# A change to a kernel

A Trainium2 kernel in raw Bass. Each change is traced through the code before it is run; then its result is given, and at the end why.

## The inputs

From the reference program:

~~~python
kernel_name = 'mk_adj_preln_d1_adj_r2_cc79fe'
_drawn_inputs = setup_inputs
def setup_inputs(seed: int=0):
    np.random.seed(seed)
    _w = jnp.asarray
    def _rec_inputs():
        import jax
        import jax.numpy as jnp
        _gk = jax.random.key(seed)
        x = -0.0002928 + 1 * jax.random.normal(jax.random.fold_in(_gk, 1), (64, 128, 128), jnp.float32)
        _a = jax.random.bernoulli(jax.random.fold_in(_gk, 2), 0.0625, (64, 128, 128))
        adj = _a.astype(jnp.int32)
        return (x, adj)
    x, adj = _rec_inputs()
    def _L0_gnn_setup():
        import jax, jax.numpy as jnp
        import numpy as np
        OUT = 128
        NUM_LAYERS = 3
        def _gru_cell(inp, h, w_ih, w_hh, b_ih, b_hh):
            gi = inp @ w_ih.T + b_ih
            gh = h @ w_hh.T + b_hh
            i_r, i_z, i_n = jnp.split(gi, 3, axis=-1)
            h_r, h_z, h_n = jnp.split(gh, 3, axis=-1)
            r = jax.nn.sigmoid(i_r + h_r)
            z = jax.nn.sigmoid(i_z + h_z)
            n = jnp.tanh(i_n + r * h_n)
            return (1.0 - z) * n + z * h
        key = jax.random.key(seed)
        ks = jax.random.split(key, 8)
        B, N, D = (32, 256, 128)
        x = jax.random.normal(ks[0], (B, N, D), dtype=jnp.float32)
        adj = jax.random.randint(ks[1], (B, N, N), 0, 2, dtype=jnp.int32)
        s = 1.0 / np.sqrt(OUT)
        weight = jax.random.uniform(ks[2], (NUM_LAYERS, OUT, OUT), jnp.float32, -s, s)
        w_ih = jax.random.uniform(ks[3], (3 * OUT, OUT), jnp.float32, -s, s)
        w_hh = jax.random.uniform(ks[4], (3 * OUT, OUT), jnp.float32, -s, s)
        b_ih = jax.random.uniform(ks[5], (3 * OUT,), jnp.float32, -s, s)
        b_hh = jax.random.uniform(ks[6], (3 * OUT,), jnp.float32, -s, s)
        return {'x': x, 'adj': adj, 'weight': weight, 'w_ih': w_ih, 'w_hh': w_hh, 'b_ih': b_ih, 'b_hh': b_hh}
    _L0_gnn_all = _L0_gnn_setup()
    _L0_gnn_in = {k: v for k, v in _L0_gnn_all.items() if k in ('weight', 'w_ih', 'w_hh', 'b_ih', 'b_hh')}
    del _L0_gnn_all
    return {'x': x, 'adj': adj, 'L0_gnn_weight': _L0_gnn_in['weight'], 'L0_gnn_w_ih': _L0_gnn_in['w_ih'], 'L0_gnn_w_hh': _L0_gnn_in['w_hh'], 'L0_gnn_b_ih': _L0_gnn_in['b_ih'], 'L0_gnn_b_hh': _L0_gnn_in['b_hh']}
def setup_inputs(seed=0):
    import zlib
    import numpy as np
    out = dict(_drawn_inputs(seed))
    spreads = {}
    factors = {}
    for name, (base, spread) in spreads.items():
        noise = np.random.default_rng([zlib.crc32(name.encode()), seed]).standard_normal(out[name].shape)
        drawn = base * np.exp(spread * noise) if base else spread * noise
        out[name] = jnp.asarray(drawn.astype(out[name].dtype))
    for name, factor in factors.items():
        out[name] = (out[name] * factor).astype(out[name].dtype)
    return out
~~~

## The kernel

This version passes the check below. Parts that the changes do not touch are left out, as marked.

~~~python
from contextlib import ExitStack
import concourse.bass as bass
from concourse import mybir
def gnn_residual_kernel(nc, x, adj, weight, w_ih, w_hh, b_ih, b_hh, out):
    f32, f32r, i32 = mybir.dt.float32, mybir.dt.float32r, mybir.dt.int32
    ALU = mybir.AluOpType
    ACT = mybir.ActivationFunctionType
    B, N, D = x.shape
    L = weight.shape[0]
    P = 128
    assert N == P and D == P and L == 3
    PER = 4
    COLS = PER * N
    GROUPS = B // PER
    EPS = 1e-5
    order = [(0, 0), (0, 1), (0, 2), (1, 0), (1, 1), (0, 3), (2, 0), (1, 2), (2, 1)]
    for i in range(4, GROUPS - 2):
        order += [(l, i - l) for l in range(L)]
    F = GROUPS - 1
    order += [(0, F - 1), (1, F - 2), (0, F), (2, F - 3), (1, F - 1), (1, F), (2, F - 2), (2, F - 1), (2, F)]
    STEPS = len(order)
    at = {s: n for n, s in enumerate(order)}
    assert STEPS == L * GROUPS
    def transpose_slot(n):
        l, g = order[n]
        made = at[(l - 1, g)] if l else max(g - 3, -2)
        return max(n - 2, made + 2)
    def aggregate_slot(n):
        return max(transpose_slot(n) if order[n][0] else 0, n - 1)
    FIRST = 3 * L + 2
    RING = 3
    PERIOD = 2 * L
    ROUNDS = (STEPS - 10 - FIRST) // PERIOD
    AFTER = FIRST + ROUNDS * PERIOD
    LAST = STEPS + 2
# ... lines 36 to 39 left out
    with ctx:
        def sb(name, shape, dt=f32):
            return ctx.enter_context(nc.sbuf_tensor(name, shape, dt))
        def sem(name):
            return ctx.enter_context(nc.semaphore(name))
        def layer_sems(name):
            return [sem(f"{name}_{l}") for l in range(L)]
        x_all = sb("x_all", [P, B * D])
        mask_all = sb("mask_all", [P, B * N])
        adj_raw = [sb(f"adj_raw{p}", [P, PER, N], i32) for p in range(2)]
        out_rows = [sb(f"out_rows{p}", [P, PER, D]) for p in range(2)]
        ident = sb("ident", [P, P])
        w_nat = sb("w_nat", [P, L, P])
        wih_nat = sb("wih_nat", [P, 3, P])
        whh_nat = sb("whh_nat", [P, 3, P])
# ... lines 55 to 58 left out
        whh_hi = sb("whh_hi", [P, 3 * P], f32r)
        whh_lo = sb("whh_lo", [P, 3 * P], f32r)
# ... lines 61 to 83 left out
        def bank(name):
            return ctx.enter_context(nc.psum_tensor(name, [P, COLS], f32))
        ps_t = [bank("ps_t0"), bank("ps_t1")]
        ps_out, ps_g, ps_hn, ps_r, ps_in, ps_z = (bank(f"ps_{b}") for b in ("out", "g", "hn", "r", "in", "z"))
        ps_whhT, ps_wihT, ps_wT, ps_v = ps_hn, ps_r, ps_in, [ps_z, ps_out, ps_out]
        x_loaded = [sem(f"x_loaded{p}") for p in range(2)]
        adj_loaded = [sem(f"adj_loaded{p}") for p in range(2)]
        stored = [sem(f"stored{p}") for p in range(2)]
        w_loaded, wih_loaded, whh_loaded, b_loaded = sem("w_loaded"), sem("wih_loaded"), sem("whh_loaded"), sem("b_loaded")
        ident_zero, ident_ready, power_ready = sem("ident_zero"), sem("ident_ready"), sem("power_ready")
        wT_made, wihT_made, whhT_made, v_made = sem("wT_made"), sem("wihT_made"), sem("whhT_made"), sem("v_made")
        wT_ready, wihT_ready, bias_ready = sem("wT_ready"), sem("wihT_ready"), sem("bias_ready")
        weights_hi, weights_lo = sem("weights_hi"), sem("weights_lo")
        bn_done, stats_done, var_done, rstd_done = sem("bn_done"), sem("stats_done"), sem("var_done"), sem("rstd_done")
        mean_negated = sem("mean_negated")
        centred, relu_done, mask_done, h0_done = sem("centred"), sem("relu_done"), sem("mask_done"), sem("h0_done")
        transposed = layer_sems("transposed")
        nat_done = layer_sems("nat_done")
        h_hi_done, h_lo_done = layer_sems("h_hi_done"), layer_sems("h_lo_done")
        aggregated = layer_sems("aggregated")
        g_hi_done, g_lo_done = layer_sems("g_hi_done"), layer_sems("g_lo_done")
        hn_made, r_made, in_made, z_made = (layer_sems(s) for s in ("hn_made", "r_made", "in_made", "z_made"))
        r_done, z_done, rh_done, pre_done = (layer_sems(s) for s in ("r_done", "z_done", "rh_done", "pre_done"))
        n_done, diff_done, zd_done, h_done = (layer_sems(s) for s in ("n_done", "diff_done", "zd_done", "h_done"))
        out_transposed, out_ready = sem("out_transposed"), sem("out_ready")
        class Step:
            def __init__(self, n, it):
                self.n, self.l, self.g0 = n, *order[n]
                self.it = it
                self.g = self.g0 + 2 * it
                self.parity = self.g0 % 2
                self.pair = self.g0 // 2 + it
                self.in_loop = not isinstance(it, int)
                self.ring = n % RING
            def user(self):
                return [Step(self.n - RING, self.it)] if self.n >= RING else []
            def before(self):
                return Step(self.n - 1, self.it) if self.n else None
        def prepared(s, it, stage, when):
            def time(n):
                if n == s:
                    return "own"
                return "early" if stage == "transpose" and aggregate_slot(n) == s else "late"
            slot_of = transpose_slot if stage == "transpose" else aggregate_slot
            return [Step(n, it) for n in range(max(s - 3, 0), min(s + 6, STEPS)) if slot_of(n) == s and time(n) == when]
        def transposed_before(st):
            return Step(st.n - 2, st.it) if st.n >= 2 else None
        def first_steps(s, it, lead, done):
            n = s + lead
            return [Step(n, it)] if n < STEPS and order[n][0] == 0 and order[n][1] >= done else []
        def run_slots(eng, slot):
            for s in range(FIRST):
                slot(s, 0)
            with eng.Fori(0, ROUNDS) as it:
                for s in range(FIRST, FIRST + PERIOD):
                    slot(s, it)
            for s in range(AFTER, LAST):
                slot(s, 0)
        SPARE = [(1, 2), (2, GROUPS - 1)]
        def state(l, st):
            return h_spare if (l, st.g0) in SPARE and not st.in_loop else h[l][st.parity]
        def gates(s, it):
            return [Step(s, it)] if 0 <= s < STEPS else []
        def soon(st):
            return not st.in_loop and any(n.l == st.l + 1 and n.g0 == st.g0 for n in prepared(st.n + 2, 0, "transpose", "early"))
        FINAL = Step(STEPS - 1, 0)
        HALVES = [slice(k * COLS // 2, (k + 1) * COLS // 2) for k in range(2)]
        Z_BANKS, OUT_BANKS = [ps_z, ps_g], [ps_hn, ps_in]
        V_MADE = {0: 1, 3: 2}
        V_TAKEN = {2: 1, 4: 2}
        EARLY = [Step(at[(0, g)], 0) for g in range(3)]
        block = ctx.enter_context(nc.Block())
        @block.sync
        def _(sp):
            def load(g, p):
                sp.dma_start(x_all[:, bass.ts(g, COLS)].rearrange("n (b d) -> n b d", d=D),
                             x_v[:, bass.ts(g, PER), :]).then_inc(x_loaded[p], 16)
                sp.dma_start(adj_raw[p][:, :, :], adj_v[:, bass.ts(g, PER), :]).then_inc(adj_loaded[p], 16)
            def load_after(g, p):
                sp.wait_ge(stats_done, g + 1)
                sp.wait_ge(mask_done, g + 1)
                load(g + 2, p)
            def store(g, p):
                sp.wait_ge(out_ready, g + 1)
                sp.dma_start(out_v[:, bass.ts(g, PER), :], out_rows[p][:, :, :]).then_inc(stored[p], 16)
            STORES_BEHIND = 4
            for p in range(2):
                load(p, p)
            with nc.allow_non_contiguous_dma(reason="columns of biases"):
                sp.dma_start(bi[:, :], b_ih.rearrange("(c p) -> p c", p=P)).then_inc(b_loaded, 16)
                sp.dma_start(bh[:, :], b_hh.rearrange("(c p) -> p c", p=P)).then_inc(b_loaded, 16)
            for g in range(STORES_BEHIND):
                load_after(g, g % 2)
            with sp.Fori(0, (GROUPS - 2 - STORES_BEHIND) // 2) as it:
                for p in range(2):
                    load_after(2 * it + (STORES_BEHIND + p), p)
                    store(2 * it + p, p)
            for g in range(GROUPS - 2 - STORES_BEHIND, GROUPS - 1):
                store(g, g % 2)
            for k in range(2):
                graphs = slice(k * PER // 2, (k + 1) * PER // 2)
                sp.wait_ge(out_ready, GROUPS + k)
                sp.dma_start(out_v[:, (GROUPS - 1) * PER + graphs.start:(GROUPS - 1) * PER + graphs.stop, :],
                             out_rows[1][:, graphs, :]).then_inc(stored[1], 16)
            sp.wait_ge(stored[0], 16 * (GROUPS // 2))
            sp.wait_ge(stored[1], 16 * (GROUPS // 2 + 1))
        @block.gpsimd
        def _(pool):
            pool.memset(ident[:, :], 0.0).then_inc(ident_zero, 1)
            pool.memset(half_power[:, :], -0.5).then_inc(power_ready, 1)
            pool.wait_ge(ident_zero, 1)
            pool.affine_select(out=ident[:, :], in_=ident[:, :], compare_op=ALU.not_equal, fill=1.0, base=0,
                               pattern=[[-1, P]], channel_multiplier=1).then_inc(ident_ready, 1)
            pool.wait_ge(power_ready, 1)
            def inverse_deviation(st):
                pool.wait_ge(var_done, st.g + 1)
                pool.tensor_tensor(rstd[st.parity][:, :], var_eps[st.parity][:, :], half_power[:, :], ALU.pow) \
                    .then_inc(rstd_done, 1)
            def first_state(st):
                pool.wait_ge(h_lo_done[0], st.g + 1)
                if st.g0 >= 2 or st.in_loop:
                    pool.wait_ge(diff_done[0], st.g - 1)
                pool.tensor_tensor(h[0][st.parity][:, :], h_hi[0][st.parity][:, :].bitcast(f32),
                                   h_lo[0][st.parity][:, :].bitcast(f32), ALU.add).then_inc(h0_done, 1)
            def difference(st):
                pool.wait_ge(n_done[st.l], st.g + 1)
                if st.l == 0:
                    pool.wait_ge(h0_done, st.g + 1)
                for last in st.user():
                    pool.wait_ge(h_done[last.l], last.g + 1)
                pool.tensor_tensor(zd[st.ring][:, :], state(st.l, st)[:, :], n_sb[st.ring][:, :], ALU.subtract) \
                    .then_inc(diff_done[st.l], 1)
            def update(st):
                pool.wait_ge(z_done[st.l], st.g + 1)
                pool.wait_ge(diff_done[st.l], st.g + 1)
                pool.tensor_tensor(zd[st.ring][:, :], z_sb[st.ring][:, :], zd[st.ring][:, :], ALU.mult) \
                    .then_inc(zd_done[st.l], 1)
            def state_lo(st):
                pool.wait_ge(h_hi_done[st.l + 1], st.g + 1)
                pool.tensor_tensor(h_lo[st.l + 1][st.parity][:, :], state(st.l + 1, st)[:, :],
                                   h_hi[st.l + 1][st.parity][:, :].bitcast(f32), ALU.subtract) \
                    .then_inc(h_lo_done[st.l + 1], 1)
            def slot(s, it):
                if s == 0:
                    for st in EARLY:
                        inverse_deviation(st)
                for st in gates(s - 1, it):
                    if st.n != FINAL.n:
                        difference(st)
                        update(st)
                for st in gates(s - 2, it):
                    if st.l < L - 1:
                        state_lo(st)
                for when in ("own", "early", "late"):
                    for st in prepared(s, it, "transpose", when):
                        if st.l == 0:
                            first_state(st)
                for st in first_steps(s, it, 4, 3):
                    inverse_deviation(st)
            run_slots(pool, slot)
        @block.scalar
        def _(act):
            act.dma_start(w_nat[:, :, :], weight.rearrange("l d e -> d l e")).then_inc(w_loaded, 16)
            act.dma_start(wih_nat[:, :, :], w_ih.rearrange("(c p) e -> p c e", p=P)).then_inc(wih_loaded, 16)
            act.dma_start(whh_nat[:, :, :], w_hh.rearrange("(c p) e -> p c e", p=P)).then_inc(whh_loaded, 16)
            act.wait_ge(power_ready, 1)
            act.activation(warm[:, :], half_power[:, :], ACT.Sigmoid)
            act.wait_ge(wT_made, 1)
            act.copy(wT[:, :, :].rearrange("p l d -> p (l d)"), ps_wT[:, 0:L * P]).then_inc(wT_ready, 1)
            act.wait_ge(wihT_made, 1)
            act.copy(wihT[:, :], ps_wihT[:, 0:3 * P]).then_inc(wihT_ready, 1)
            act.wait_ge(whhT_made, 1)
            act.copy(whh_hi[:, :], ps_whhT[:, 0:3 * P]).then_inc(weights_hi, 1)
            def v_part_hi(l):
                act.wait_ge(v_made, l + 1)
                act.copy(v_hi[l][:, :], ps_v[l][:, 0:3 * P]).then_inc(weights_hi, 1)
            def centre(st):
                act.wait_ge(mean_negated, st.g)
                if st.g0 >= 2:
                    act.wait_ge(aggregated[0], st.g - 1)
                    act.wait_ge(transposed[0], st.g - 1)
                for b in range(PER):
                    ins = act.activation(relu_nat[st.parity][:, b * D:(b + 1) * D],
                                         x_all[:, st.g * COLS + b * D:st.g * COLS + (b + 1) * D], ACT.Relu,
                                         bias=minus_mean[st.parity][:, b:b + 1])
                ins.then_inc(centred, 1)
            def take_transposed(st):
                act.wait_ge(transposed[st.l], st.g + 1)
                if st.l == 0:
                    if st.g0 >= 2 or st.in_loop:
                        act.wait_ge(z_made[0], st.g - 1)
                        act.wait_ge(h0_done, st.g - 1)
                    act.copy(h_hi[0][st.parity][:, :], ps_t[st.n % 2][:, :]).then_inc(h_hi_done[0], 1)
                else:
                    for last in st.user():
                        act.wait_ge(aggregated[last.l], last.g + 1)
                    act.copy(nat[st.ring][:, :], ps_t[st.n % 2][:, :]).then_inc(nat_done[st.l], 1)
            def aggregate_hi(st):
                act.wait_ge(aggregated[st.l], st.g + 1)
                for last in st.user():
                    act.wait_ge(z_made[last.l], last.g + 1)
                act.copy(g_hi[st.ring][:, :], ps_g[:, :]).then_inc(g_hi_done[st.l], 1)
            def reset_gate(st):
                act.wait_ge(r_made[st.l], st.g + 1)
                for last in st.user():
                    act.wait_ge(rh_done[last.l], last.g + 1)
                act.activation(r_sb[st.ring][:, :], ps_r[:, :], ACT.Sigmoid, bias=b_rz[:, 0:1]).then_inc(r_done[st.l], 1)
            def update_gate(st):
                act.wait_ge(z_made[st.l], st.g + 1)
                for last in st.user():
                    act.wait_ge(zd_done[last.l], last.g + 1)
                act.activation(z_sb[st.ring][:, :], ps_z[:, :], ACT.Sigmoid, bias=b_rz[:, 1:2]).then_inc(z_done[st.l], 1)
            def final_update_gate(st):
                for k, cols in enumerate(HALVES):
                    act.wait_ge(z_made[st.l], st.g + 1 + k)
                    act.activation(z_sb[st.ring][:, cols], Z_BANKS[k][:, cols], ACT.Sigmoid, bias=b_rz[:, 1:2]) \
                        .then_inc(z_done[st.l], 1)
            def candidate(st):
                act.wait_ge(pre_done[st.l], st.g + 1)
                for last in st.user():
                    act.wait_ge(h_done[last.l], last.g + 1)
                act.activation(n_sb[st.ring][:, :], rh[st.ring][:, :], ACT.Tanh, bias=bi[:, 2:3]).then_inc(n_done[st.l], 1)
            def state_hi(st):
                act.wait_ge(h_done[st.l], st.g + 1)
                if st.g0 >= 2 or st.in_loop:
                    act.wait_ge(z_made[st.l + 1], st.g - 1)
                act.copy(h_hi[st.l + 1][st.parity][:, :], state(st.l + 1, st)[:, :]).then_inc(h_hi_done[st.l + 1], 1)
            def slot(s, it):
                for when in ("own", "early"):
                    for st in prepared(s, it, "transpose", when):
                        if s or when == "own":
                            take_transposed(st)
                for st in gates(s - 2, it):
                    if soon(st):
                        state_hi(st)
                for st in gates(s - 1, it):
                    if st.n == FINAL.n:
                        final_update_gate(st)
                    else:
                        update_gate(st)
                for st in prepared(s, it, "aggregate", "own"):
                    aggregate_hi(st)
                if s == 0:
                    v_part_hi(0)
                    centre(EARLY[1])
                    act.wait_ge(bias_ready, 1)
                for st in gates(s, it):
                    reset_gate(st)
                if s == 0:
                    for st in prepared(s, it, "transpose", "early"):
                        take_transposed(st)
                for st in prepared(s, it, "aggregate", "late"):
                    aggregate_hi(st)
                if s == 0:
                    centre(EARLY[2])
                for st in prepared(s, it, "transpose", "late"):
                    take_transposed(st)
                for st in gates(s, it):
                    candidate(st)
                for st in gates(s - 1, it):
                    if st.l < L - 1 and not soon(st):
                        state_hi(st)
                if s in V_TAKEN:
                    v_part_hi(V_TAKEN[s])
            run_slots(act, slot)
        @block.vector
        def _(dve):
            def row_statistics(st):
                dve.wait_ge(x_loaded[st.parity], 16 * (st.pair + 1))
                for b in range(PER):
                    ins = dve.bn_stats(stats[st.parity][:, b, :], x_all[:, bass.ds(st.g * COLS + b * D, D)])
                ins.then_inc(bn_done, 1)
            def mask(st):
                dve.wait_ge(adj_loaded[st.parity], 16 * (st.pair + 1))
                if st.in_loop:
                    dve.wait_ge(bn_done, st.g + 1)
                dve.tensor_scalar(mask_all[:, bass.ts(st.g, COLS)],
                                  adj_raw[st.parity][:, :, :].rearrange("s b t -> s (b t)"),
                                  0, None, ALU.not_equal).then_inc(mask_done, 1)
            def aggregate_statistics(st):
                if not st.in_loop:
                    dve.wait_ge(bn_done, st.g + 1)
                for b in range(PER):
                    ins = dve.bn_aggr(mean_var[st.parity][:, b, :], stats[st.parity][:, b, :])
                ins.then_inc(stats_done, 1)
                dve.wait_ge(stats_done, st.g + 1)
                dve.tensor_scalar(var_eps[st.parity][:, :], mean_var[st.parity][:, :, 1], EPS, None, ALU.add) \
                    .then_inc(var_done, 1)
            def negate_mean(st):
                dve.tensor_scalar(minus_mean[st.parity][:, :], mean_var[st.parity][:, :, 0], -1.0, None, ALU.mult) \
                    .then_inc(mean_negated, 1)
            def centre(st):
                if st.g0 >= 2 or st.in_loop:
                    dve.wait_ge(aggregated[0], st.g - 1)
                    dve.wait_ge(transposed[0], st.g - 1)
                for b in range(PER):
                    ins = dve.tensor_scalar(relu_nat[st.parity][:, b * D:(b + 1) * D],
                                            x_all[:, bass.ds(st.g * COLS + b * D, D)],
                                            mean_var[st.parity][:, b, 0:1], 0.0, ALU.subtract, ALU.max)
                ins.then_inc(centred, 1)
            def scale(st):
                rows = relu_nat[st.parity][:, :].rearrange("n (b d) -> n b d", d=D)
                dve.wait_ge(centred, st.g + 1)
                dve.wait_ge(rstd_done, st.g + 1)
                dve.tensor_tensor(rows, rows, rstd[st.parity][:, :].unsqueeze(2).broadcast_to([P, PER, D]), ALU.mult) \
                    .then_inc(relu_done, 1)
            def first_state_lo(st):
                dve.wait_ge(h_hi_done[0], st.g + 1)
                if st.g0 >= 2 or st.in_loop:
                    dve.wait_ge(h0_done, st.g - 1)
                dve.tensor_tensor(h_lo[0][st.parity][:, :], ps_t[st.n % 2][:, :], h_hi[0][st.parity][:, :].bitcast(f32),
                                  ALU.subtract).then_inc(h_lo_done[0], 1)
            def aggregate_lo(st):
                dve.wait_ge(g_hi_done[st.l], st.g + 1)
                dve.tensor_tensor(g_lo[st.ring][:, :], ps_g[:, :], g_hi[st.ring][:, :].bitcast(f32), ALU.subtract) \
                    .then_inc(g_lo_done[st.l], 1)
            def reset_product(st):
                dve.wait_ge(hn_made[st.l], st.g + 1)
                dve.wait_ge(r_done[st.l], st.g + 1)
                for last in st.user():
                    dve.wait_ge(n_done[last.l], last.g + 1)
                dve.scalar_tensor_tensor(out=rh[st.ring][:, :], in0=ps_hn[:, :], scalar=bh[:, 2:3], in1=r_sb[st.ring][:, :],
                                         op0=ALU.add, op1=ALU.mult).then_inc(rh_done[st.l], 1)
            def candidate_input(st):
                dve.wait_ge(in_made[st.l], st.g + 1)
                dve.wait_ge(rh_done[st.l], st.g + 1)
                dve.tensor_tensor(rh[st.ring][:, :], ps_in[:, :], rh[st.ring][:, :], ALU.add).then_inc(pre_done[st.l], 1)
            def new_state(st):
                dve.wait_ge(zd_done[st.l], st.g + 1)
# ... lines 413 to 416 left out
            def final_new_state(st):
                dve.wait_ge(n_done[st.l], st.g + 1)
                dve.tensor_tensor(zd[st.ring][:, :], state(st.l, st)[:, :], n_sb[st.ring][:, :], ALU.subtract) \
                    .then_inc(diff_done[st.l], 1)
                dve.wait_ge(diff_done[st.l], st.g + 1)
                for k, cols in enumerate(HALVES):
                    dve.wait_ge(z_done[st.l], st.g + 1 + k)
                    dve.tensor_tensor(zd[st.ring][:, cols], z_sb[st.ring][:, cols], zd[st.ring][:, cols], ALU.mult) \
                        .then_inc(zd_done[st.l], 1)
                    dve.wait_ge(zd_done[st.l], st.g + 1 + k)
                    dve.tensor_tensor(h[L][st.parity][:, cols], n_sb[st.ring][:, cols], zd[st.ring][:, cols], ALU.add) \
                        .then_inc(h_done[st.l], 1)
            def final_residual(st):
                dve.wait_ge(stored[st.parity], 16 * st.pair)
                rows = out_rows[st.parity][:, :, :].rearrange("n b d -> n (b d)")
                for k, cols in enumerate(HALVES):
                    dve.wait_ge(out_transposed, st.g + 1 + k)
                    dve.tensor_tensor(rows[:, cols], OUT_BANKS[k][:, cols],
                                      x_all[:, st.g * COLS + cols.start:st.g * COLS + cols.stop], ALU.add) \
                        .then_inc(out_ready, 1)
            def residual(st):
                dve.wait_ge(out_transposed, st.g + 1)
                if st.g0 >= 2 or st.in_loop:
                    dve.wait_ge(stored[st.parity], 16 * st.pair)
                dve.tensor_tensor(out_rows[st.parity][:, :, :].rearrange("n b d -> n (b d)"), ps_out[:, :],
                                  x_all[:, bass.ts(st.g, COLS)], ALU.add).then_inc(out_ready, 1)
            row_statistics(EARLY[0])
            aggregate_statistics(EARLY[0])
            centre(EARLY[0])
            mask(EARLY[0])
            scale(EARLY[0])
            row_statistics(EARLY[1])
            aggregate_statistics(EARLY[1])
            negate_mean(EARLY[1])
            def v_part_lo(l):
                dve.wait_ge(weights_hi, l + 2)
                dve.tensor_tensor(v_lo[l][:, :], ps_v[l][:, 0:3 * P], v_hi[l][:, :].bitcast(f32), ALU.subtract) \
                    .then_inc(weights_lo, 1)
            def slot(s, it):
                def first_states_lo(when):
                    for st in prepared(s, it, "transpose", when):
                        if st.l == 0:
                            first_state_lo(st)
                if s == 0:
                    dve.wait_ge(weights_hi, 1)
                    dve.tensor_tensor(whh_lo[:, :], ps_whhT[:, 0:3 * P], whh_hi[:, :].bitcast(f32), ALU.subtract) \
                        .then_inc(weights_lo, 1)
                first_states_lo("own")
                for st in prepared(s, it, "aggregate", "own"):
                    aggregate_lo(st)
                if s == 0:
                    v_part_lo(0)
                    dve.wait_ge(b_loaded, 32)
                    dve.tensor_tensor(b_rz[:, :], bi[:, 0:2], bh[:, 0:2], ALU.add).then_inc(bias_ready, 1)
                    scale(EARLY[1])
                    mask(EARLY[1])
                    row_statistics(EARLY[2])
                for st in first_steps(s, it, 4, 3):
                    row_statistics(st)
                    mask(st)
                    aggregate_statistics(st)
                for st in first_steps(s, it, 3, 3):
                    centre(st)
                    scale(st)
                if s == FINAL.n:
                    residual(Step(s - 2, it))
                for st in gates(s, it):
                    reset_product(st)
                first_states_lo("early")
                if s == 0:
                    aggregate_statistics(EARLY[2])
                    negate_mean(EARLY[2])
                    mask(EARLY[2])
                hurry = [st for st in gates(s - 1, it) if soon(st)]
                if hurry:
                    candidate_input(Step(s, it))
                    new_state(hurry[0])
                for st in prepared(s, it, "aggregate", "late"):
                    aggregate_lo(st)
                if not hurry:
                    for st in gates(s, it):
                        candidate_input(st)
                if s == 0:
                    scale(EARLY[2])
                first_states_lo("late")
                for st in gates(s - 1, it):
                    if st.n == FINAL.n:
                        final_new_state(st)
                    elif not soon(st):
                        new_state(st)
                for st in gates(s - 2, it):
                    if st.n == FINAL.n:
                        final_residual(st)
                    elif st.l == L - 1 and s != FINAL.n:
                        residual(st)
                if s in V_TAKEN:
                    v_part_lo(V_TAKEN[s])
            run_slots(dve, slot)
        @block.tensor
        def _(pe):
            def transpose4(dst, src):
                for b in range(PER):
                    ins = pe.transpose(dst[:, b * P:(b + 1) * P], src[:, b * P:(b + 1) * P], ident[:, :])
                return ins
            def transpose_state(st):
                if st.l == 0:
                    src = relu_nat[st.parity]
                    pe.wait_ge(relu_done, st.g + 1)
                else:
                    src = state(st.l, st)
# ... lines 527 to 529 left out
                    pe.wait_ge(h_lo_done[0], last.g + 1)
                elif last:
                    pe.wait_ge(nat_done[last.l], last.g + 1)
                transpose4(ps_t[st.n % 2], src).then_inc(transposed[st.l], 1)
            def transpose_out(st):
                pe.wait_ge(h_done[L - 1], st.g + 1)
                if st.g0 or st.in_loop:
                    pe.wait_ge(out_ready, st.g)
                transpose4(ps_out, h[L][st.parity]).then_inc(out_transposed, 1)
            def final_transpose_out(st):
                for k, cols in enumerate(HALVES):
                    pe.wait_ge(h_done[L - 1], st.g + 1 + k)
                    for b in range(cols.start, cols.stop, P):
                        ins = pe.transpose(OUT_BANKS[k][:, b:b + P], h[L][st.parity][:, b:b + P], ident[:, :])
                    ins.then_inc(out_transposed, 1)
            def aggregate(st):
                if st.l == 0:
                    rows = relu_nat[st.parity]
                    pe.wait_ge(relu_done, st.g + 1)
                    pe.wait_ge(mask_done, st.g + 1)
                else:
                    rows = nat[st.ring]
                    pe.wait_ge(nat_done[st.l], st.g + 1)
                last = st.before()
                if last:
                    pe.wait_ge(g_lo_done[last.l], last.g + 1)
                for b in range(PER):
                    cols = slice(b * P, (b + 1) * P)
                    ins = pe.matmul(ps_g[:, cols], rows[:, cols], mask_all[:, bass.ds(st.g * COLS + b * N, N)],
                                    start=True, stop=True)
                ins.then_inc(aggregated[st.l], 1)
            def product(ps, w_hi, w_lo, gate, a_hi, a_lo, start, stop, cols=slice(0, COLS)):
                rows = slice(gate * P, (gate + 1) * P)
                pe.matmul(ps[:, cols], w_hi[:, rows], a_hi[:, cols], start=start, stop=False)
                pe.matmul(ps[:, cols], w_hi[:, rows], a_lo[:, cols], start=False, stop=False)
                return pe.matmul(ps[:, cols], w_lo[:, rows], a_hi[:, cols], start=False, stop=stop)
            def state_part(st, ps, gate, stop, **part):
                return product(ps, whh_hi, whh_lo, gate, h_hi[st.l][st.parity], h_lo[st.l][st.parity], True, stop, **part)
            def aggregate_part(st, ps, gate, start, **part):
                return product(ps, v_hi[st.l], v_lo[st.l], gate, g_hi[st.ring], g_lo[st.ring], start, True, **part)
            def hidden_candidate(st):
                pe.wait_ge(h_hi_done[st.l], st.g + 1)
                pe.wait_ge(h_lo_done[st.l], st.g + 1)
                last = st.before()
                if last:
                    pe.wait_ge(rh_done[last.l], last.g + 1)
                state_part(st, ps_hn, 2, True).then_inc(hn_made[st.l], 1)
            def reset(st):
                pe.wait_ge(h_hi_done[st.l], st.g + 1)
                pe.wait_ge(h_lo_done[st.l], st.g + 1)
                last = st.before()
                if last:
                    pe.wait_ge(r_done[last.l], last.g + 1)
                state_part(st, ps_r, 0, False)
                pe.wait_ge(g_hi_done[st.l], st.g + 1)
                pe.wait_ge(g_lo_done[st.l], st.g + 1)
                if st.g0 == 0 and not st.in_loop:
                    pe.wait_ge(weights_lo, st.l + 2)
                aggregate_part(st, ps_r, 0, False).then_inc(r_made[st.l], 1)
            def input_candidate(st):
                last = st.before()
                if last:
                    pe.wait_ge(pre_done[last.l], last.g + 1)
                aggregate_part(st, ps_in, 2, True).then_inc(in_made[st.l], 1)
            def update(st):
                last = st.before()
                if last:
                    pe.wait_ge(z_done[last.l], last.g + 1)
                for ps, cols in zip(Z_BANKS, HALVES) if st.n == FINAL.n else [(ps_z, slice(0, COLS))]:
                    state_part(st, ps, 1, False, cols=cols)
                    aggregate_part(st, ps, 1, False, cols=cols).then_inc(z_made[st.l], 1)
            def keep_busy(n):
                for _ in range(n):
                    pe.matmul(ps_g[:, 0:P], ident[:, :], ident[:, :], start=True, stop=True)
            pe.wait_ge(ident_ready, 1)
            keep_busy(8)
            pe.wait_ge(w_loaded, 16)
            for l in range(L):
                ins = pe.transpose(ps_wT[:, l * P:(l + 1) * P], w_nat[:, l, :], ident[:, :])
            ins.then_inc(wT_made, 1)
            pe.wait_ge(wih_loaded, 16)
            for c in range(3):
                ins = pe.transpose(ps_wihT[:, c * P:(c + 1) * P], wih_nat[:, c, :], ident[:, :])
            ins.then_inc(wihT_made, 1)
            pe.wait_ge(whh_loaded, 16)
            for c in range(3):
                ins = pe.transpose(ps_whhT[:, c * P:(c + 1) * P], whh_nat[:, c, :], ident[:, :])
            ins.then_inc(whhT_made, 1)
            def make_v(l):
                if l == 0:
                    pe.wait_ge(wT_ready, 1)
                    pe.wait_ge(wihT_ready, 1)
                if l == 2:
                    pe.wait_ge(weights_lo, 3)
                pe.matmul(ps_v[l][:, 0:3 * P], wT[:, l, :], wihT[:, :], start=True, stop=True).then_inc(v_made, 1)
            def slot(s, it):
                def transposes(when):
                    for st in prepared(s, it, "transpose", when):
                        transpose_state(st)
                def aggregates(when):
                    for st in prepared(s, it, "aggregate", when):
                        aggregate(st)
                transposes("own")
                if s == 0:
                    aggregates("own")
                    make_v(0)
                    pe.wait_ge(weights_lo, 1)
                if s != FINAL.n:
                    for st in gates(s, it):
                        hidden_candidate(st)
                if s:
                    aggregates("own")
                    transposes("early")
                for st in gates(s, it):
                    reset(st)
                if s == FINAL.n:
                    transpose_out(Step(s - 2, it))
                    hidden_candidate(FINAL)
                if s == 0:
                    transposes("early")
                aggregates("late")
                transposes("late")
                for st in gates(s - 2, it):
                    if st.n == FINAL.n:
                        final_transpose_out(st)
                    elif st.l == L - 1 and s != FINAL.n:
                        transpose_out(st)
                for st in gates(s, it):
                    input_candidate(st)
                    update(st)
                if s in V_MADE:
                    make_v(V_MADE[s])
            run_slots(pe, slot)
_INS = ["x", "adj", "L0_gnn_weight", "L0_gnn_w_ih", "L0_gnn_w_hh", "L0_gnn_b_ih", "L0_gnn_b_hh"]
_OUTS = [((64, 128, 128), "float32")]
def kernel(**inputs):
# ... lines 666 to 671 left out
    for name in _INS:
        a = _np.ascontiguousarray(inputs[name])
        arrays[f"in_{name}_dram"] = a
        args.append(nc.dram_tensor(f"in_{name}_dram", a.shape, _mybir.dt.from_np(a.dtype), kind="ExternalInput").ap())
    for i, (shape, dtype) in enumerate(_OUTS):
        dt = _mybir.dt.from_np(_np.dtype(dtype))
        args.append(nc.dram_tensor(f"out_{i}_dram", shape, dt, kind="ExternalOutput").ap())
# ... lines 679 to 682 left out
~~~

## The check

Each version is built for the chip and then run in the instruction-level simulator with its race detector on. The run must end, and the outputs must be finite and agree with the reference within bounds. A version can fail by a data race, a semaphore race, a deadlock, NaN or inf, wrong values, a read of memory that it has not written, or a refusal by the build. The simulator fills memory that was never written with NaN and refuses most reads of bytes that still belong to an earlier tile.

## Change 1, to the kernel above

~~~diff
--- before.py
+++ after.py
@@ -96,7 +96,7 @@
         weights_hi, weights_lo = sem("weights_hi"), sem("weights_lo")
         bn_done, stats_done, var_done, rstd_done = sem("bn_done"), sem("stats_done"), sem("var_done"), sem("rstd_done")
         mean_negated = sem("mean_negated")
-        centred, relu_done, mask_done, h0_done = sem("centred"), sem("relu_done"), sem("mask_done"), sem("h0_done")
+        centred, relu_done, mask_done, early_mask_done, h0_done = sem("centred"), sem("relu_done"), sem("mask_done"), sem("early_mask_done"), sem("h0_done")
         transposed = layer_sems("transposed")
         nat_done = layer_sems("nat_done")
         h_hi_done, h_lo_done = layer_sems("h_hi_done"), layer_sems("h_lo_done")
@@ -105,6 +105,7 @@
         hn_made, r_made, in_made, z_made = (layer_sems(s) for s in ("hn_made", "r_made", "in_made", "z_made"))
         r_done, z_done, rh_done, pre_done = (layer_sems(s) for s in ("r_done", "z_done", "rh_done", "pre_done"))
         n_done, diff_done, zd_done, h_done = (layer_sems(s) for s in ("n_done", "diff_done", "zd_done", "h_done"))
+        rows_copied, late_out_ready = sem("rows_copied"), sem("late_out_ready")
         out_transposed, out_ready = sem("out_transposed"), sem("out_ready")
         class Step:
             def __init__(self, n, it):
@@ -149,6 +150,13 @@
         FINAL = Step(STEPS - 1, 0)
         HALVES = [slice(k * COLS // 2, (k + 1) * COLS // 2) for k in range(2)]
         Z_BANKS, OUT_BANKS = [ps_z, ps_g], [ps_hn, ps_in]
+        def wait_for_mask(eng, g):
+            if isinstance(g, int) and g in (1, 2):
+                eng.wait_ge(early_mask_done, g)
+            elif isinstance(g, int) and g == 0:
+                eng.wait_ge(mask_done, 1)
+            else:
+                eng.wait_ge(mask_done, g - 1)
         V_MADE = {0: 1, 3: 2}
         V_TAKEN = {2: 1, 4: 2}
         EARLY = [Step(at[(0, g)], 0) for g in range(3)]
@@ -161,10 +169,12 @@
                 sp.dma_start(adj_raw[p][:, :, :], adj_v[:, bass.ts(g, PER), :]).then_inc(adj_loaded[p], 16)
             def load_after(g, p):
                 sp.wait_ge(stats_done, g + 1)
-                sp.wait_ge(mask_done, g + 1)
+                wait_for_mask(sp, g)
                 load(g + 2, p)
             def store(g, p):
                 sp.wait_ge(out_ready, g + 1)
+                store_rows(g, p)
+            def store_rows(g, p):
                 sp.dma_start(out_v[:, bass.ts(g, PER), :], out_rows[p][:, :, :]).then_inc(stored[p], 16)
             STORES_BEHIND = 4
             for p in range(2):
@@ -178,11 +188,14 @@
                 for p in range(2):
                     load_after(2 * it + (STORES_BEHIND + p), p)
                     store(2 * it + p, p)
-            for g in range(GROUPS - 2 - STORES_BEHIND, GROUPS - 1):
+            for g in range(GROUPS - 2 - STORES_BEHIND, GROUPS - 3):
                 store(g, g % 2)
+            for k, g in enumerate((GROUPS - 3, GROUPS - 2)):
+                sp.wait_ge(late_out_ready, k + 1)
+                store_rows(g, g % 2)
             for k in range(2):
                 graphs = slice(k * PER // 2, (k + 1) * PER // 2)
-                sp.wait_ge(out_ready, GROUPS + k)
+                sp.wait_ge(out_ready, GROUPS - 2 + k)
                 sp.dma_start(out_v[:, (GROUPS - 1) * PER + graphs.start:(GROUPS - 1) * PER + graphs.stop, :],
                              out_rows[1][:, graphs, :]).then_inc(stored[1], 16)
             sp.wait_ge(stored[0], 16 * (GROUPS // 2))
@@ -223,17 +236,35 @@
                 pool.tensor_tensor(h_lo[st.l + 1][st.parity][:, :], state(st.l + 1, st)[:, :],
                                    h_hi[st.l + 1][st.parity][:, :].bitcast(f32), ALU.subtract) \
                     .then_inc(h_lo_done[st.l + 1], 1)
+            def mask(st):
+                pool.wait_ge(adj_loaded[st.parity], 16 * (st.pair + 1))
+                pool.tensor_scalar(mask_all[:, bass.ts(st.g, COLS)],
+                                   adj_raw[st.parity][:, :, :].rearrange("s b t -> s (b t)"),
+                                   0, None, ALU.not_equal).then_inc(early_mask_done, 1)
+            def late_residual(st):
+                pool.wait_ge(rows_copied, st.g - FINAL.g + 3)
+                rows = out_rows[st.parity][:, :, :].rearrange("n b d -> n (b d)")
+                pool.tensor_tensor(rows, rows, x_all[:, bass.ts(st.g, COLS)], ALU.add).then_inc(late_out_ready, 1)
             def slot(s, it):
                 if s == 0:
-                    for st in EARLY:
-                        inverse_deviation(st)
+                    inverse_deviation(EARLY[0])
+                    inverse_deviation(EARLY[1])
+                    mask(EARLY[1])
+                    mask(EARLY[2])
+                    inverse_deviation(EARLY[2])
+                made = [st for st in gates(s - 2, it) if st.l < L - 1]
                 for st in gates(s - 1, it):
                     if st.n != FINAL.n:
                         difference(st)
+                        for new in made:
+                            if soon(new):
+                                state_lo(new)
                         update(st)
-                for st in gates(s - 2, it):
-                    if st.l < L - 1:
-                        state_lo(st)
+                for new in made:
+                    if not soon(new):
+                        state_lo(new)
+                if s in (FINAL.n, FINAL.n + 1):
+                    late_residual(Step(s - 2, it))
                 for when in ("own", "early", "late"):
                     for st in prepared(s, it, "transpose", when):
                         if st.l == 0:
@@ -243,17 +274,17 @@
             run_slots(pool, slot)
         @block.scalar
         def _(act):
+            act.dma_start(whh_nat[:, :, :], w_hh.rearrange("(c p) e -> p c e", p=P)).then_inc(whh_loaded, 16)
             act.dma_start(w_nat[:, :, :], weight.rearrange("l d e -> d l e")).then_inc(w_loaded, 16)
             act.dma_start(wih_nat[:, :, :], w_ih.rearrange("(c p) e -> p c e", p=P)).then_inc(wih_loaded, 16)
-            act.dma_start(whh_nat[:, :, :], w_hh.rearrange("(c p) e -> p c e", p=P)).then_inc(whh_loaded, 16)
             act.wait_ge(power_ready, 1)
             act.activation(warm[:, :], half_power[:, :], ACT.Sigmoid)
+            act.wait_ge(whhT_made, 1)
+            act.copy(whh_hi[:, :], ps_whhT[:, 0:3 * P]).then_inc(weights_hi, 1)
             act.wait_ge(wT_made, 1)
             act.copy(wT[:, :, :].rearrange("p l d -> p (l d)"), ps_wT[:, 0:L * P]).then_inc(wT_ready, 1)
             act.wait_ge(wihT_made, 1)
             act.copy(wihT[:, :], ps_wihT[:, 0:3 * P]).then_inc(wihT_ready, 1)
-            act.wait_ge(whhT_made, 1)
-            act.copy(whh_hi[:, :], ps_whhT[:, 0:3 * P]).then_inc(weights_hi, 1)
             def v_part_hi(l):
                 act.wait_ge(v_made, l + 1)
                 act.copy(v_hi[l][:, :], ps_v[l][:, 0:3 * P]).then_inc(weights_hi, 1)
@@ -298,6 +329,10 @@
                     act.wait_ge(z_made[st.l], st.g + 1 + k)
                     act.activation(z_sb[st.ring][:, cols], Z_BANKS[k][:, cols], ACT.Sigmoid, bias=b_rz[:, 1:2]) \
                         .then_inc(z_done[st.l], 1)
+            def copy_rows(st):
+                act.wait_ge(out_transposed, st.g + 1)
+                act.wait_ge(stored[st.parity], 16 * st.pair)
+                act.copy(out_rows[st.parity][:, :, :].rearrange("n b d -> n (b d)"), ps_out[:, :]).then_inc(rows_copied, 1)
             def candidate(st):
                 act.wait_ge(pre_done[st.l], st.g + 1)
                 for last in st.user():
@@ -329,6 +364,8 @@
                     act.wait_ge(bias_ready, 1)
                 for st in gates(s, it):
                     reset_gate(st)
+                if s in (FINAL.n, FINAL.n + 1):
+                    copy_rows(Step(s - 2, it))
                 if s == 0:
                     for st in prepared(s, it, "transpose", "early"):
                         take_transposed(st)
@@ -423,6 +460,7 @@
                     dve.wait_ge(z_done[st.l], st.g + 1 + k)
                     dve.tensor_tensor(zd[st.ring][:, cols], z_sb[st.ring][:, cols], zd[st.ring][:, cols], ALU.mult) \
                         .then_inc(zd_done[st.l], 1)
+                for k, cols in enumerate(HALVES):
                     dve.wait_ge(zd_done[st.l], st.g + 1 + k)
                     dve.tensor_tensor(h[L][st.parity][:, cols], n_sb[st.ring][:, cols], zd[st.ring][:, cols], ALU.add) \
                         .then_inc(h_done[st.l], 1)
@@ -445,9 +483,10 @@
             centre(EARLY[0])
             mask(EARLY[0])
             scale(EARLY[0])
+            dve.wait_ge(weights_hi, 1)
+            dve.tensor_tensor(whh_lo[:, :], ps_whhT[:, 0:3 * P], whh_hi[:, :].bitcast(f32), ALU.subtract) \
+                .then_inc(weights_lo, 1)
             row_statistics(EARLY[1])
-            aggregate_statistics(EARLY[1])
-            negate_mean(EARLY[1])
             def v_part_lo(l):
                 dve.wait_ge(weights_hi, l + 2)
                 dve.tensor_tensor(v_lo[l][:, :], ps_v[l][:, 0:3 * P], v_hi[l][:, :].bitcast(f32), ALU.subtract) \
@@ -457,11 +496,10 @@
                     for st in prepared(s, it, "transpose", when):
                         if st.l == 0:
                             first_state_lo(st)
-                if s == 0:
-                    dve.wait_ge(weights_hi, 1)
-                    dve.tensor_tensor(whh_lo[:, :], ps_whhT[:, 0:3 * P], whh_hi[:, :].bitcast(f32), ALU.subtract) \
-                        .then_inc(weights_lo, 1)
                 first_states_lo("own")
+                if s == 0:
+                    aggregate_statistics(EARLY[1])
+                    negate_mean(EARLY[1])
                 for st in prepared(s, it, "aggregate", "own"):
                     aggregate_lo(st)
                 if s == 0:
@@ -469,7 +507,6 @@
                     dve.wait_ge(b_loaded, 32)
                     dve.tensor_tensor(b_rz[:, :], bi[:, 0:2], bh[:, 0:2], ALU.add).then_inc(bias_ready, 1)
                     scale(EARLY[1])
-                    mask(EARLY[1])
                     row_statistics(EARLY[2])
                 for st in first_steps(s, it, 4, 3):
                     row_statistics(st)
@@ -478,15 +515,12 @@
                 for st in first_steps(s, it, 3, 3):
                     centre(st)
                     scale(st)
-                if s == FINAL.n:
-                    residual(Step(s - 2, it))
                 for st in gates(s, it):
                     reset_product(st)
                 first_states_lo("early")
                 if s == 0:
                     aggregate_statistics(EARLY[2])
                     negate_mean(EARLY[2])
-                    mask(EARLY[2])
                 hurry = [st for st in gates(s - 1, it) if soon(st)]
                 if hurry:
                     candidate_input(Step(s, it))
@@ -507,7 +541,7 @@
                 for st in gates(s - 2, it):
                     if st.n == FINAL.n:
                         final_residual(st)
-                    elif st.l == L - 1 and s != FINAL.n:
+                    elif st.l == L - 1 and s < FINAL.n:
                         residual(st)
                 if s in V_TAKEN:
                     v_part_lo(V_TAKEN[s])
@@ -533,7 +567,9 @@
                 transpose4(ps_t[st.n % 2], src).then_inc(transposed[st.l], 1)
             def transpose_out(st):
                 pe.wait_ge(h_done[L - 1], st.g + 1)
-                if st.g0 or st.in_loop:
+                if st.n == FINAL.n - 1:
+                    pe.wait_ge(rows_copied, 1)
+                elif st.g0 or st.in_loop:
                     pe.wait_ge(out_ready, st.g)
                 transpose4(ps_out, h[L][st.parity]).then_inc(out_transposed, 1)
             def final_transpose_out(st):
@@ -546,7 +582,7 @@
                 if st.l == 0:
                     rows = relu_nat[st.parity]
                     pe.wait_ge(relu_done, st.g + 1)
-                    pe.wait_ge(mask_done, st.g + 1)
+                    wait_for_mask(pe, st.g)
                 else:
                     rows = nat[st.ring]
                     pe.wait_ge(nat_done[st.l], st.g + 1)
@@ -603,6 +639,10 @@
                     pe.matmul(ps_g[:, 0:P], ident[:, :], ident[:, :], start=True, stop=True)
             pe.wait_ge(ident_ready, 1)
             keep_busy(8)
+            pe.wait_ge(whh_loaded, 16)
+            for c in range(3):
+                ins = pe.transpose(ps_whhT[:, c * P:(c + 1) * P], whh_nat[:, c, :], ident[:, :])
+            ins.then_inc(whhT_made, 1)
             pe.wait_ge(w_loaded, 16)
             for l in range(L):
                 ins = pe.transpose(ps_wT[:, l * P:(l + 1) * P], w_nat[:, l, :], ident[:, :])
@@ -611,10 +651,6 @@
             for c in range(3):
                 ins = pe.transpose(ps_wihT[:, c * P:(c + 1) * P], wih_nat[:, c, :], ident[:, :])
             ins.then_inc(wihT_made, 1)
-            pe.wait_ge(whh_loaded, 16)
-            for c in range(3):
-                ins = pe.transpose(ps_whhT[:, c * P:(c + 1) * P], whh_nat[:, c, :], ident[:, :])
-            ins.then_inc(whhT_made, 1)
             def make_v(l):
                 if l == 0:
                     pe.wait_ge(wT_ready, 1)
@@ -643,9 +679,10 @@
                 for st in gates(s, it):
                     reset(st)
                 if s == FINAL.n:
+                    hidden_candidate(FINAL)
                     transpose_out(Step(s - 2, it))
-                    hidden_candidate(FINAL)
-                if s == 0:
+                if s == 0:
+                    input_candidate(EARLY[0])
                     transposes("early")
                 aggregates("late")
                 transposes("late")
@@ -655,7 +692,8 @@
                     elif st.l == L - 1 and s != FINAL.n:
                         transpose_out(st)
                 for st in gates(s, it):
-                    input_candidate(st)
+                    if s:
+                        input_candidate(st)
                     update(st)
                 if s in V_MADE:
                     make_v(V_MADE[s])
~~~

### Trace

1. Hunks in diff order.
 - Semaphores `early_mask_done`, `rows_copied`, `late_out_ready` are added.
 - `wait_for_mask(eng, g)` maps a group to a mask semaphore value.
 - SP: `load_after` uses the helper; `store` is split; the tail stores wait on `late_out_ready`; the final halves wait on `out_ready` at `GROUPS - 2 + k`.
 - Pool: `mask` for EARLY[1] and EARLY[2]; `late_residual`; `state_lo` moves between `difference` and `update` when `soon`.
 - ACT: the whh load and copy go first; `copy_rows` runs at FINAL.n and FINAL.n+1.
 - DVE: `final_new_state` becomes two loops; `whh_lo` moves ahead of the slots; EARLY[1] statistics are split; two masks and two residuals are removed.
 - PE: the `transpose_out` wait changes; the whh transposes go first; `input_candidate(EARLY[0])` moves into the middle of slot 0; `hidden_candidate(FINAL)` precedes `transpose_out`.

2. Constants: B=64, so GROUPS=16, STEPS=48, F=15. `order` starts (0,0),(0,1),(0,2),(1,0),(1,1),(0,3),(2,0),(1,2),(2,1): nine entries. The loop i=4..13 adds 30, for indices 9..38, ending (0,13),(1,12),(2,11). The tail is 39 (0,14), 40 (1,13), 41 (0,15), 42 (2,12), 43 (1,14), 44 (1,15), 45 (2,13), 46 (2,14), 47 (2,15). FIRST=11, PERIOD=6, ROUNDS=(48-10-11)//6=4, AFTER=35, LAST=50.

3. Mask counts. DVE now masks g=0 (mask_done 1), skips 1 and 2, then masks g=3 (2), so g gives mask_done g-1. The helper: g=0 waits 1, g=1,2 wait early 1,2, and g≥3 waits g-1. In loops g is an expression, taking the else branch. The loop PE aggregates must have g≥3. Slots 11..16 handle groups from about 3 or 4 up, so this holds. SP's loop has g=4+p+2it, waiting g-1 ≥ 3. Consistent.

4. DVE's `mask` waits on `bn_done` only in the loop, for row statistics, so its loss for EARLY costs no order. Pool `mask(EARLY[1])`: `adj_loaded[1]` at 16, from the first load. EARLY[2]: `adj_loaded[0]` at 32, whose load runs in `load_after(0)`, needing `stats_done` 1 and `mask_done` 1, both DVE prologue. No cycle. Load of group 3 into adj_raw[1] needs `stats_done` 2 and early 1; group 4 into adj_raw[0] needs `stats_done` 3 and early 2. Both follow the mask that reads the buffer.
 Could early 1 be met by the wrong increment? Both come from Pool in order; the second waits additionally on a later DMA. Completion order on Pool across cores: the semaphore fires after all eight cores, and the two run in queue order.

5. Does Pool block before something EARLY[1] needs? `inverse_deviation(EARLY[0])` waits `var_done` 1; EARLY[1] waits `var_done` 2, made by DVE in slot 0 after `first_states_lo("own")`. That waits `h_hi_done[0]` 1, from ACT after `transposed[0]` 1. It also waits nothing of h0 for g0=0. PE's own transpose of step 0 needs `relu_done` 1, which needs `rstd_done` 1. Fine. Pool then does masks 1 and 2, then rstd of EARLY[2] at `var_done` 3, DVE's `aggregate_statistics(EARLY[2])` after `reset_product(0)`. Does anything before that need Pool beyond it?
 `first_states_lo("early")` also precedes it. `transpose_slot(0)=max(-2,0)`: made = max(0-3,-2) = -2, so slot 0. n=1: made -2, max(-1,0)=0. n=2: made -1, max(0,1)=1. `aggregate_slot(1)`=max(0,0)=0, so step 1 transposes in slot 0 and is "early"; its aggregate in slot 0 is "late". DVE's first_state_lo(1) needs h_hi[0] parity 1, from ACT after `transposed[0]` 2. PE's early transpose follows reset(0) and input_candidate(0), needing `relu_done` 2, i.e. scale(EARLY[1]), i.e. `centred` 2 and `rstd_done` 2. ACT's `centre(EARLY[1])` follows `v_part_hi(0)` and needs `mean_negated` 1. All earlier than Pool's third rstd. EARLY[2]'s mask needs only loaded adj 2. No cycle there.

6. h0 for step 0 is made on Pool after slot 0's three rstds. Who waits for `h0_done` before? `difference(0)` in Pool slot 1, later on the same queue; ACT/DVE first-state of g0=2 in slot 1. DVE does not need it in slot 0. Good.

7. Slot 0 DVE/PE/ACT cycle with whh first. PE: whh transposes into ps_hn, then w into ps_in, wih into ps_r. ACT copies whh_hi (`weights_hi` 1), then wT, wihT. DVE prologue: `scale(EARLY[0])` needs rstd 1, then `weights_hi` 1, then `whh_lo` with `weights_lo` 1. PE slot 0: transpose 0, aggregate 0 (`mask_done` 1), make_v(0) into ps_z, `weights_lo` 1, hidden_candidate(0) into ps_hn: overwrites ps_hn after whh_lo was read and, through it, whh_hi copied. It waits `h_hi_done`, `h_lo_done` 1. Then reset(0) into ps_r: wihT was read by ACT; `make_v(0)` waits `wihT_ready`, same queue. `weights_lo` 2 comes from v_part_lo(0): `weights_hi` 2. Values of weights_hi: 1 whh, 2.. v. Good.
 v_part_lo order: whh_lo increments 1 then v_lo[0] 2, both on DVE.

8. `input_candidate(EARLY[0])` at slot 0, after reset(0): last is None, writes ps_in, formerly ps_wT, read by ACT, `wT_ready` waited in make_v. `aggregate_part` needs g_hi/g_lo[0] (waited in reset) and v. Then `if s:` skips the second call. `in_made[0]` is still one per step. EARLY[0] has n=0: correct.
 Does DVE's EARLY[1] statistics moving past `first_states_lo("own")` matter? ACT: slot 0: take_transposed(0), aggregate_hi(0), v_part_hi(0), centre(1) waits `mean_negated` 1. DVE: first_state_lo(0), aggregate_statistics(1), negate, aggregate_lo(0) waits g_hi. No circle. `bn_done` 2 follows row_statistics(EARLY[1]). The `mean_var` to `negate_mean` read has `stats_done` waited.
 `minus_mean` for EARLY[2] uses parity 0, value `mean_negated` 2: centre waits `st.g`=2. Good.
 var_eps[0] and rstd[0] for EARLY[2]: aggregate_statistics(EARLY[2]) overwrites var_eps[0], read by Pool's rstd 0; DVE's scale(0) waited `rstd_done` 1. Pool overwriting rstd[0] follows `var_done` 3, after scale(0) on DVE and later waits. Unchanged.

9. Pool `state_lo` early when `soon(new)`. At slot s, `made` is step s-2, `difference(s-1)` runs first, then state_lo(s-2), then update(s-1). Does `difference(s-1)` wait on anything needing state_lo(s-2)? It needs `n_done` of s-1, needing `pre_done` of s-1, needing in_made and rh_done of s-1. Formerly it stood before also. Moving state_lo earlier needs `h_hi_done` of s-2, from ACT `state_hi` in slot s when soon(st) for gates(s-2), before update_gate(s-1). ACT's state_hi waits `h_done` of s-2, from DVE new_state in slot s-1, which waits `zd_done` (s-2), Pool's slot s-1. Good. Overwriting h_lo's buffer: state_hi waits `z_made` g-1. Slots where difference is skipped (s-1=47): made is step 46, l=2, so empty. With s=0 and no gates(s-1), made is empty too. Slot 49 the same. Since `soon` needs `not in_loop`, loop slots are unchanged.

10. Tail DVE: `elif st.l == L - 1 and s < FINAL.n`. Formerly s=47: residual(45) early; s=48: residual(46); s=49: final. Now s=47 and 48 are skipped on DVE. So `out_ready` increments: residuals for (2,0)..(2,12) give 13, i.e. GROUPS-3. Is step 42 (2,12) done at s=44<47: yes. The final halves give 14 and 15; SP waits 16-2+k = 14, 15. Match. SP stores: range(10,13) uses `out_ready` 11..13. Match. Groups 13, 14 use `late_out_ready` 1, 2.

11. ACT `copy_rows(Step(45))` at slot 47: `out_transposed` 14, stored[1] ≥ 16*6=96: pair 13//2=6, six stores of parity 1 (1,3,5,7,9,11). SP stores group 11 earlier. Group 14: stored[0] ≥ 112: seven stores (0..12). Good. `late_residual`: `st.g - FINAL.g + 3` = 13-15+3=1, and 2. Pool reads out_rows and x_all in SBUF. Good. The final wait uses stored[1] at 16*9: parity-1 groups 1,3..13 are 7, plus two halves: 9. stored[0] 8. `final_residual` waits stored[1] ≥ 16*7=112, which includes group 13's store; that store waits late_out_ready 1. Good.

12. ps_out hazards. transpose_out(45) at PE slot 47: waits `out_ready` 13, group 12's residual. transpose_out(46) at slot 48: st.n=46=FINAL.n-1, waits `rows_copied` 1. Good. At slot 47 `transpose_out(Step(45))` is after hidden_candidate(FINAL), which waits rh_done of step 46. Cycle? reset_product(46) is DVE slot 46. Fine. transpose_out(45) needs `h_done[2]` 14, new_state(45) in DVE slot 46 or hurry. No dependency on slot 47.
 ACT slot 47: reset_gate(47), copy_rows(45), then candidate(47). r_made(47) precedes transpose_out on PE. Good. ACT slot 48: update gate of FINAL first (z_made, both halves), then copy_rows(46), waiting `out_transposed` 15. PE slot 48 transpose_out(46) needs h_done 15, from DVE slot 47 `new_state(46)`, needing Pool update(46) in slot 47. Pool slot 47: difference(46), update(46), then late_residual(45). Good: no circle.

13. `final_transpose_out` writes ps_hn and ps_in halves: ps_hn read by reset_product(47), ps_in by candidate_input(47), both before h_done(47). It waits `h_done` 16 and 17. final_new_state's two loops: `zd_done` 16,17 and h_done 16,17 counts are kept, and the waits on zd_done remain per half. Pool's zd increments on layer 2 end at 15; DVE supplies 16 and 17; `diff_done` 16 from DVE follows. Is DVE's zd_done ordered after Pool's 15? new_state(46) waited on `zd_done` 15 on DVE before. Good.

14. Semaphore meetings: `out_ready` 14: the first final_residual half, only DVE. SP ordering is clean. `rows_copied` only ACT; Pool waits 1, 2; PE waits 1. `whh_loaded` is one DMA. Legality: Pool `tensor_scalar` with int32 in and f32 out in SBUF, `not_equal`: the same form as DVE's; the Trainium skill does not list it for GpSimd or forbid it, and no PSUM is touched. ACT copy from PSUM to SBUF is legal. The three added semaphores fit.

15. PE aggregate for g=1 (slot 0 "late") waits early 1, while Pool's masks follow rstd 1 in queue. PE's aggregate(1) needs relu 2 anyway. EARLY[2] aggregates at slot max(transpose_slot only if l, n-1)=1. Pool reaches mask 2 without PE. DVE slot 0 end needs scale(EARLY[2]), ACT `centre(EARLY[2])`, `aggregated[0]` 1 and `transposed[0]` 1; all available.
 ACT slot 0 order: reset_gate(0), take_transposed(1), aggregate_hi(1), centre(2). aggregate_hi(1) needs aggregated 2: PE waits g_lo_done 1 and mask early 1. Fine.
 DVE: candidate_input(0) waits in_made 1, now earlier. aggregate_lo(1) "late" precedes it. Good.

16. Weighing: every new count matches its producer, and each moved block keeps its waits. The riskiest new access is transpose_out(46) overwriting ps_out that ACT copies; it is closed by `pe.wait_ge(rows_copied, 1)`. Left-out lines of new_state and transpose_state are untouched by the diff. The residual doubt is Pool's integer `tensor_scalar`. The forecast is a pass.

Verdict before the run: it passes the check (chance of passing: 85 in 100).

### Result

The version was refused by the build.

~~~text
AssertionError: tensor_scalar on nc.gpsimd: op0=not_equal and op1=bypass must each be one of bypass, add, subtract, mult, max, min, is_equal, is_gt, is_ge, is_le, is_lt, the Pool engine's TENSOR_SCALAR op set (neuron-cc: NCC_IXCG966 "Instruction engine check failed (Pool)"; a bit-vector op pair is a Vector-engine-only form there, NCC_IBIR766). not_equal and the bit-vector ops run on nc.vector.tensor_scalar; divide, pow, mod and abs_max on neither engine's tensor_scalar
  line 274, in _: run_slots(pool, slot)
  line 137, in run_slots: slot(s, 0)
  line 252, in slot: mask(EARLY[1])
  line 241, in mask: pool.tensor_scalar(mask_all[:, bass.ts(st.g, COLS)],
~~~

## Trying a fix

The build refuses `mask(EARLY[1])`, the first new Pool mask reached in slot 0. Its `pool.tensor_scalar` uses `op0=not_equal`, with bypass as op1, and `not_equal` is outside the Pool op set that the message lists. Change 1 set this off by copying the Vector engine's comparison into Pool's `mask`; `mask(EARLY[2])` would call the same line. The DVE mask may keep it. Pool's older `affine_select` with `not_equal` is another instruction, and its `pow` is a `tensor_tensor`. A repair that keeps this `tensor_scalar` on Pool must supply 1.0 for every nonzero entry and 0.0 for zero, using listed ops. Two `is_equal` comparisons with 0 do so: the first yields 1 only for zero, and the second inverts it. This keeps both masks on Pool and the full meaning of `not_equal`, which `is_gt` would lose for negative values.

~~~diff
--- before.py
+++ after.py
@@ -241,5 +241,5 @@
                 pool.tensor_scalar(mask_all[:, bass.ts(st.g, COLS)],
                                    adj_raw[st.parity][:, :, :].rearrange("s b t -> s (b t)"),
-                                   0, None, ALU.not_equal).then_inc(early_mask_done, 1)
+                                   0, 0, ALU.is_equal, ALU.is_equal).then_inc(early_mask_done, 1)
             def late_residual(st):
                 pool.wait_ge(rows_copied, st.g - FINAL.g + 3)
~~~

Both operations are in the printed Pool set, and their composition maps 0 to 0.0 and nonzero to 1.0. The instruction count, buffers and `early_mask_done` increments stay the same, so the mask waits still match. The remaining risk is a build rule on the integer input or second immediate, or a later ordering fault hidden by the refusal. The traced tail counts 14 and 15 and the `rows_copied` waits appear sound, so a pass is likely. Chance of passing: 87 in 100.

The patched version passed the check.

The patched version passed, so the build accepts the `is_equal` pair on Pool, and no second fault shows. The check ran `adj` of 0 and 1, so the result for negative entries rests on the arithmetic, and nothing was run on a chip. The patch cures the fault for the check, adds no wait and gives up no overlap or part of the change. The other place is the DVE queue, whose `mask` may use `not_equal`, but that would take the two early masks off Pool again.

## Why change 1 failed

The rule comes from the message: each op of a `tensor_scalar` must belong to the set of the engine that issues it, and an op that is not given counts as `bypass`. Before the change, both early masks were issued by `dve.tensor_scalar`, where `not_equal` is legal, so the Pool rule never applied to them. The refusal comes while the program is built, before any count or wait is tested.

On a chip. The build refuses this version, so no program exists and nothing reaches a chip.

The trace in hindsight. Step 14 is the wrong one: it passes the new Pool instruction as "the same form as DVE's". It took an operation accepted on the Vector engine as accepted on Pool. Step 16 named it the residual doubt, yet forecast a pass.

The printed kernel gave a warning rather than the list: its only `ALU.not_equal` in a `tensor_scalar` is `dve.tensor_scalar` in `mask`. In the printed lines before the change, Pool uses `not_equal` only as `compare_op` in `affine_select`, another instruction, and has no `tensor_scalar` at all.

Step 4's "Completion order on Pool across cores" argument holds: each mask's increment fires only after all eight cores have finished that instruction.

Step 15's "Pool reaches mask 2 without PE" is false, though it played no part in the refusal: both Pool masks stand behind `inverse_deviation(EARLY[1])`, whose `var_done` 2 follows `first_states_lo("own")` on DVE and so, as step 5 says, PE's transpose of step 0.

The mask counts of steps 3 and 4 stand by recount, and the patched version passed with them unchanged.

To carry over. When a `tensor_scalar` is written for Pool or moves there from the Vector engine, check each of its ops against Pool's own op set; `not_equal` is outside it, and use on the Vector engine or in `affine_select` proves nothing.
